# A change to a kernel

A Trainium2 kernel in raw Bass. Each change is traced through the code before it is run; then its result is given, and at the end why.

## The inputs

From the reference program:

~~~python
kernel_name = 'mk_gnn_preln_d4_gnn_r8_7b6047'
~~~

The reference program's inputs, by name, type and shape:

~~~text
x: float32 [6250, 128]
src: int32 [200000]
dst: int32 [200000]
edge_attr_20: float32 [200000, 20]
edge_type_64: int32 [200000]
edge_weight1: float32 [200000, 1]
L0_gnn_W1: float32 [128, 128]
L0_gnn_b1: float32 [128]
L0_gnn_W2: float32 [128, 128]
L0_gnn_b2: float32 [128]
L1_gnn_W_in: float32 [128, 128]
L1_gnn_W_f1: float32 [20, 128]
L1_gnn_b_f1: float32 [128]
L1_gnn_W_f2: float32 [128, 128]
L1_gnn_b_f2: float32 [128]
L1_gnn_W_o1: float32 [128, 128]
L1_gnn_b_o1: float32 [128]
L1_gnn_W_o2: float32 [128, 128]
L1_gnn_b_o2: float32 [128]
L2_gnn_Wl: float32 [128, 128]
L2_gnn_bl: float32 [128]
L2_gnn_Wr: float32 [128, 128]
L2_gnn_br: float32 [128]
L2_gnn_We: float32 [1, 128]
L2_gnn_att: float32 [128]
L2_gnn_bias_out: float32 [128]
L2_gnn_bn_gamma: float32 [128]
L2_gnn_bn_beta: float32 [128]
L3_gnn_rel_embed_weight: float32 [64, 128]
L3_gnn_W: float32 [128, 128]
~~~

## The kernel

This version passes the check below. Parts that the changes do not touch are left out, as marked.

~~~python
from contextlib import ExitStack
import concourse.bass as bass
from concourse import mybir
F32 = mybir.dt.float32
BF16 = mybir.dt.bfloat16
I32 = mybir.dt.int32
ALU = mybir.AluOpType
ACT = mybir.ActivationFunctionType
AX = mybir.AxisListType.X
P = 128
NODES = 6250
D = 128
# ... lines 13 to 19 left out
KG = 4
GE = KG * P
U = 4
NG = (EDGES // GE + 1 + WIN + U - 1) // U * U
# ... lines 24 to 29 left out
RW = 4
# ... lines 31 to 39 left out
NL = NG + 5 * U
# ... lines 41 to 51 left out
        self.counts = {}
# ... lines 53 to 60 left out
def program(nc, x, src, dst, attr, etype, weight, W1, b1, W2, b2, W_in, W_f1, b_f1, W_f2, b_f2,
# ... lines 62 to 64 left out
    def sb(stack, name, shape, dt=F32):
        return stack.enter_context(nc.sbuf_tensor(name, shape, dt))
# ... lines 67 to 72 left out
    with top:
# ... lines 74 to 88 left out
        iota_b = sb(top, "iota_b", [P, P], BF16)
        iota_f, half_less = sb(top, "iota_f", [P, P]), sb(top, "half_less", [P, WP + 1])
        ident = sb(top, "ident", [P, P])
        ident_b = sb(top, "ident_b", [P, P], BF16)
        own_b, far_b = sb(top, "own_b", [P, P], BF16), sb(top, "far_b", [P, P], BF16)
        before = sb(top, "before", [P, P])
        ones = sb(top, "ones", [P, P])
        ones_b = sb(top, "ones_b", [P, P], BF16)
        store = sb(top, "list_store", [P, 14 * NL])
# ... lines 98 to 114 left out
        rel2 = sb(top, "rel2", [P, 2 * D], BF16)
        part_id = sb(top, "part_id", [P, 2])
# ... lines 117 to 124 left out
        k.nc, k.since, k.link, k.chain, k.linked, k.sem, k.sb, k.pb = nc, since, link, chain, linked, sem, sb, pb
# ... lines 126 to 128 left out
        k.iota_b, k.iota_f, k.half_less, k.ident, k.ident_b, k.own_b, k.far_b = iota_b, iota_f, half_less, ident, ident_b, own_b, far_b
        k.pair_lists, k.pair_bases, k.softs, k.wrows, k.gtable = pair_lists, pair_bases, softs, wrows, gtable
        k.before, k.ones, k.ones_b, k.glist, k.gbase = before, ones, ones_b, glist, gbase
        k.gsame = gsame
        k.plan, k.pbase, k.pfresh, k.store = plan, pbase, pfresh, store
# ... lines 134 to 136 left out
        k.rel, k.W_f1, k.b_f1 = rel, W_f1, b_f1
        k.weights, k.rows, k.wide, k.w_f1, k.bf1, k.rel2, k.part_id = weights, rows, wide, w_f1, bf1, rel2, part_id
        k.bf2 = bf2
        k.banks = pb(top, "banks", [P, 8, 512])
        k.psum = [k.banks[:, i, :] for i in range(8)]
# ... lines 142 to 148 left out
        k.near = sb(top, "near", [P, WP, 3 * D], BF16)
# ... lines 150 to 197 left out
def pack_edges(k, kept):
    nc, link, sb = k.nc, k.link, k.sb
# ... lines 200 to 203 left out
    xs, hs, acc, near = k.xs, k.hs, k.acc, k.near
# ... lines 205 to 471 left out
        earlier, owned, attr_out, wt_back, wt_free = sem("earlier"), sem("owned"), sem("attr_out"), sem("wt_back"), sem("wt_free")
# ... lines 473 to 577 left out
        sb = lambda name, shape, dt=F32: k.sb(own, "lists_" + name, shape, dt)
# ... lines 579 to 668 left out
        sb = lambda name, shape: k.sb(own, "sum_" + name, shape)
# ... lines 670 to 853 left out
def fresh_rows(k, near_W, near_bias=None, table_W=None, table_bias=None, rows=None):
# ... lines 855 to 859 left out
    with ExitStack() as own:
        sb = lambda name, shape, dt=F32: k.sb(own, f"{near_W}_{name}", shape, dt)
# ... lines 862 to 865 left out
        turn_ps, near_ps, table_ps = k.psum[0:2], k.psum[2:4], k.psum[4:6]
        spread = lambda b, n: wide[b][:, :].unsqueeze(1).to_broadcast([P, n, D])
# ... lines 868 to 986 left out
def clear(k):
    sems = [*k.stage.values(), *k.rows_in]
# ... lines 989 to 995 left out
class Counts:
    def __init__(self, eng):
        self.eng, self.kept = eng, {}
    def turn(self):
        self.kept = {}
# ... lines 1001 to 1008 left out
        self.sems = [k.stage[name] for name in leads]
# ... lines 1010 to 1012 left out
    def start(self, eng, *sems):
        for sem in sems:
            eng.sem_inc(sem, CREDIT - self.lead[sem.name])
    def wait(self, eng, now, sem, g, a, behind=0):
        eng.wait_ge(sem, now(g, a - behind + 1 + CREDIT - self.lead[sem.name]))
# ... lines 1018 to 1042 left out
def skewed(eng, *stages, counts=None, turn=U, total=NG, exact=False, first=None):
    most = max(lead for lead, _ in stages)
    for n in range(-most, 0):
        for lead, stage in stages:
            if n + lead >= 0:
                stage(0, n + lead)
    if first:
        first()
    whole = (total - 2 * turn) // turn * turn if exact else total
    with eng.Fori(0, whole, turn) as g:
        if counts:
            counts.turn()
        for u in range(turn):
            for lead, stage in stages:
                stage(g, u + lead)
    for n in range(whole, total):
        for lead, stage in stages:
            if n + lead < total:
                stage(0, n + lead)
# ... lines 1062 to 1090 left out
def sum_targets(k):
    nc = k.nc
    LOAD, SENT, FREE = 10, 3, 0
    FETCH, HOT, SUM, ADD = 6, 2, 1, 0
    TAKE, ATTR, HIDDEN, POSITIVE, SOFT, STORE = 10, 7, 6, 5, 1, 0
    S, H = 2 * U, U
    stages = Stages(k, dict(rel_ready=HOT, onehot_ready=HOT, summed=SUM, added=ADD, kept=ADD, attr_turned=ATTR, attrT_ready=ATTR,
# ... lines 1098 to 1102 left out
    wait, start = stages.wait, stages.start
    loads_in, gathered = k.loads_in, k.gathered
    s_load, s_gather = [k.since(x) for x in loads_in], [k.since(x) for x in gathered]
    with ExitStack() as own:
        sb = lambda name, shape, dt=F32: k.sb(own, "t_" + name, shape, dt)
# ... lines 1108 to 1114 left out
        rows, ends, rel = sb("rows", [P, S, KG, RW]), sb("ends", [P, S, KG, RW]), sb("rel", [P, H, KG])
# ... lines 1116 to 1133 left out
        def slot_count(now, g, a, each, base=0):
# ... lines 1135 to 1138 left out
        with nc.Block() as block:
# ... lines 1140 to 1265 left out
            def _(act):
# ... lines 1267 to 1277 left out
                def keep(g, a):
# ... lines 1279 to 1283 left out
                    nc.scalar.activation(k.acc[:, w, 0:D], cur[:, a % U, :].unsqueeze(1), ACT.Copy).then_inc(kept, 1)
# ... lines 1285 to 1293 left out
                def turn_attr(g, a):
# ... lines 1295 to 1298 left out
                    nc.scalar.activation(attr_t[:, a % 2, :], attr_ps[a % 2], ACT.Copy).then_inc(attrT_ready, 1)
                def sizes(g, a):
# ... lines 1301 to 1310 left out
                    if a % U == U - 1:
                        four = slice(u - U + 1, u + 1)
                        wait(act, now, size_ready, g, a)
                        nc.scalar.activation(size[:, four, :], size[:, four, :], ACT.Exp, scale=-1.0).then_inc(exps_ready, U)
                def store(g, a):
# ... lines 1316 to 1327 left out
            def _(pe):
# ... lines 1329 to 1334 left out
                def total(g, a):
# ... lines 1336 to 1339 left out
                    wait(pe, now, added, g, a, 2)
# ... lines 1341 to 1345 left out
                    last.then_inc(summed, 1)
# ... lines 1347 to 1366 left out
def sum_messages(k):
    nc, o = k.nc, 1
    LOAD, HOT, SUM, ADD = 6, 2, 1, 0
    S, H = 2 * U, U
    stages = Stages(k, dict(onehot_ready=HOT, summed=SUM, added=ADD, kept=ADD))
    onehot_ready, summed, added, kept = stages.sems
    wait, start = stages.wait, stages.start
    loads_in, by_pool = k.loads_in, k.gathered
    s_load, s_pool = [k.since(x) for x in loads_in], [k.since(x) for x in by_pool]
    with ExitStack() as own:
        rows, hot = k.sb(own, "m_rows", [P, S, KG, MW]), k.sb(own, "m_hot", [P, H, KG, P])
        cur = k.sb(own, "m_cur", [P, U, D])
        spread = [P, KG, P]
        with nc.Block() as block:
            @block.sync
            def _(sp):
                now = Counts(sp)
                def load(g, a):
                    if a % 2 == 0:
                        wait(sp, now, summed, g, a, S)
# ... lines 1387 to 1393 left out
            def _(pool):
                now = Counts(pool)
                def load(g, a):
                    if a % 2:
                        wait(pool, now, summed, g, a, S)
# ... lines 1399 to 1406 left out
            def _(dve):
# ... lines 1408 to 1411 left out
                def one_hot(g, a):
# ... lines 1413 to 1415 left out
                    wait(dve, now, summed, g, a, H)
# ... lines 1417 to 1420 left out
                def add(g, a):
                    u = a % U
                    wait(dve, now, summed, g, a)
                    wait(dve, now, added, g, a, 1)
                    wait(dve, now, kept, g, a, U)
                    nc.vector.scalar_tensor_tensor(cur[:, u, :], cur[:, (u - 1) % U, :], k.gsame[:, bass.ds(g + a, 1)],
                                                   k.psum[a % 2][:, 0:D], ALU.mult, ALU.add).then_inc(added, 1)
                skewed(dve, (HOT, one_hot), (ADD, add), counts=now, turn=S)
            @block.scalar
            def _(act):
                now = Counts(act)
                start(act, kept)
                def keep(g, a):
                    wait(act, now, added, g, a)
                    act.sem_inc(k.loading, 1)
                    wait(act, now, kept, g, a, 1)
                    act.sem_inc(k.loading, 1)
                    w = window(act, k, o, g + a)
                    nc.scalar.activation(k.acc[:, w, 0:D], cur[:, a % U, :].unsqueeze(1), ACT.Copy).then_inc(kept, 1)
                skewed(act, (ADD, keep), counts=now, turn=S)
            @block.tensor
            def _(pe):
                now = Counts(pe)
                start(pe, summed)
                def total(g, a):
                    u = a % S
                    wait(pe, now, onehot_ready, g, a)
                    wait(pe, now, added, g, a, 2)
# ... lines 1449 to 1451 left out
                    last.then_inc(summed, 1)
# ... lines 1453 to 1455 left out
def filter_messages(k):
    nc = k.nc
    HOT, TURN, FILTER, MESSAGE = 5, 4, 1, 0
    LOAD, SENT, FREE, S = 7, 3, 0, 2 * U
    stages = Stages(k, dict(rel_ready=HOT, onehot_ready=HOT, onehot_turned=TURN, onehotT_ready=TURN, far_ready=FILTER, filter_ready=FILTER,
                            carried=MESSAGE, message_ready=MESSAGE + 1))
    rel_ready, onehot_ready, onehot_turned, onehotT_ready, far_ready, filter_ready, carried, message_ready = stages.sems
    wait, start = stages.wait, stages.start
# ... lines 1464 to 1467 left out
    with ExitStack() as own:
        sb = lambda name, shape, dt=F32: k.sb(own, "f_" + name, shape, dt)
        base, group, same = k.pbase[0], sb("group", [P, NL]), sb("same", [P, NL])
        rows, pos = sb("rows", [P, S, KG, RW]), sb("pos", [P, S, KG], I32)
        rel, hot, hot_t = sb("rel", [P, S, KG]), sb("hot", [P, U, KG, P], BF16), sb("hot_t", [P, U, GE], BF16)
# ... lines 1473 to 1477 left out
        hot_ps, far_ps, filter_ps = k.psum[0].bitcast(BF16)[:, 0:GE], k.psum[4:6], k.psum[6:8]
# ... lines 1479 to 1483 left out
        def slot_count(now, g, a, each, base=0):
            return now(g, base + each * (a // S + 1), each // S)
        with nc.Block() as block:
            @block.sync
            def _(sp):
                now = Counts(sp)
                sp.dma_start(group[:, :], k.pair_bases[0, 1:2, :].broadcast_to([P, NL])).then_inc(planned, 16)
# ... lines 1491 to 1529 left out
            def _(dve):
# ... lines 1531 to 1548 left out
                def one_hot(g, a):
# ... lines 1550 to 1554 left out
                    wait(dve, now, onehot_turned, g, a, U)
# ... lines 1556 to 1558 left out
                def message(g, a):
# ... lines 1560 to 1572 left out
                    for q in range(KG):
                        span = slice(q * D, (q + 1) * D)
# ... lines 1575 to 1587 left out
            def _(act):
# ... lines 1589 to 1600 left out
                def turn(g, a):
                    wait(act, now, onehot_turned, g, a)
                    nc.scalar.activation(hot_t[:, a % U, :], hot_ps, ACT.Copy).then_inc(onehotT_ready, 1)
# ... lines 1604 to 1617 left out
                act.dma_start(k.gbase[:, :], k.bases[1:2, :].broadcast_to([P, NL])).then_inc(list_in, 16)
                act.dma_start(k.plan[1][:, :, :], k.pair_lists[1:2, 0:3, :]).then_inc(list_in, 16)
                act.dma_start(k.pbase[1][:, :], k.pair_bases[1, 0:1, :].broadcast_to([P, NL])).then_inc(list_in, 16)
            @block.tensor
            def _(pe):
# ... lines 1623 to 1625 left out
                def turn(g, a):
                    wait(pe, now, onehot_ready, g, a)
                    wait(pe, now, onehotT_ready, g, a, 1)
                    for q in range(KG):
                        last = nc.tensor.transpose(hot_ps[:, q * P:(q + 1) * P], hot[:, a % U, q, :], k.ident_b[:, :])
                    last.then_inc(onehot_turned, 1)
                def filters(g, a):
# ... lines 1633 to 1635 left out
                    wait(pe, now, onehotT_ready, g, a)
                    for q in range(KG):
                        span = slice(q * P, (q + 1) * P)
# ... lines 1639 to 1652 left out
def near_rows(pe, k, o, g, ps, hot_t, ready, value, stop=True):
# ... lines 1654 to 1661 left out
def gat_edges(k):
    nc, o = k.nc, 0
    LOAD, HERE, WEIGHT, WEIGHED, SENT, FREE = 12, 10, 8, 7, 6, 0
    COLS, KEYS, HOT, NEAR, SCORE, JOIN, MAX, SUM, ADD = 8, 7, 6, 5, 4, 3, 2, 1, 0
    S, H, R = 2 * U, 2 * U, 4 * U
    stages = Stages(k, dict(cols_ready=COLS, keys_spread=KEYS, keys_taken=KEYS, onehotT_ready=HOT, near_ready=NEAR,
                            in1=SCORE, scores=SCORE, joined=JOIN, rested=JOIN, parted=JOIN, parts_turned=JOIN, parts_taken=JOIN,
                            spread=MAX, group_max=MAX, exp_in=MAX,
                            carried=MAX, weighed=MAX, shrink=MAX, prob_turned=MAX, prob_ready=SUM, summed=SUM, added=ADD, kept=ADD))
    (cols_ready, keys_spread, keys_taken, onehotT_ready, near_ready, in1, scores, joined, rested, parted, parts_turned, parts_taken,
     spread, group_max, exp_in, carried, weighed, shrink, prob_turned, prob_ready, summed, added, kept) = stages.sems
    wait, start = stages.wait, stages.start
# ... lines 1674 to 1677 left out
    with ExitStack() as own:
        sb = lambda name, shape, dt=F32: k.sb(own, "a_" + name, shape, dt)
        rows, rel = sb("rows", [P, R, KG, RW]), sb("rel", [P, S, KG])
        weight = sb("weight", [P, S, GE], BF16)
        keys, hot_t = sb("keys", [P, 2, GE], BF16), sb("hot_t", [P, H, GE], BF16)
# ... lines 1683 to 1690 left out
        gmax, before, bounded, factor = sb("gmax", [P, 1]), sb("before", [P, U]), sb("bounded", [P, U]), sb("factor", [P, U])
        cur = k.staging[:, 0:U * XW].rearrange("p (u c) -> p u c", u=U)
        prob = sb("prob", [P, 2, GE])
        loads_in, gathered = k.loads_in, k.gathered
        near_ps, spread_ps, prob_ps, key_ps, sum_ps = k.psum[0:2], k.psum[2:4], k.psum[4], k.psum[5], k.psum[6:8]
# ... lines 1696 to 1700 left out
        def slot_count(now, g, a, each, base=0):
# ... lines 1702 to 1704 left out
        with nc.Block() as block:
            @block.sync
            def _(sp):
# ... lines 1708 to 1728 left out
                def free(g, a):
                    sp.wait_ge(summed, pairs_until(sp, k, o, g + a))
# ... lines 1731 to 1747 left out
            def _(dve):
# ... lines 1749 to 1769 left out
                def columns(g, a):
# ... lines 1771 to 1773 left out
                    nc.vector.tensor_scalar(rel[:, a % S, :], flat(row), base[:, bass.ds(g + a, 1)], None, ALU.subtract)\
                        .then_inc(cols_ready, 1)
                def one_hots(g, a):
                    wait(dve, now, keys_taken, g, a)
                    wait(dve, now, spread, g, a, H)
                    nc.vector.tensor_scalar(hot_t[:, a % H, :], keys[:, a % 2, :], k.part_id[:, 0:1], None, ALU.is_equal)\
                        .then_inc(onehotT_ready, 1)
                def meet(g, a):
# ... lines 1782 to 1787 left out
                    wait(dve, now, near_ready, g, a)
                    met = near_ps[b].rearrange("p (q d) -> p q d", d=D)
                    nc.vector.tensor_tensor(met, met, far[:, slot, :, 0:D].rearrange("p a q d -> p (a q) d"), ALU.add).then_inc(in1, 1)
                def score_edges(g, a):
                    b = a % 2
                    wait(dve, now, in1, g, a)
                    for q in range(KG):
                        last = nc.vector.scalar_tensor_tensor(work[:, q, :], near_ps[b][:, q * D:(q + 1) * D], 0.0, att8[:, :], ALU.max,
                                                              ALU.mult, accum_out=raw[:, b, q:q + 1])
                    last.then_inc(scores, 1)
                def join(g, a):
                    b = a % 2
                    wait(dve, now, scores, g, a)
# ... lines 1801 to 1810 left out
                def node_max(g, a):
                    u, b, f = a % U, a % 2, bass.ds(g + a, 1)
                    past = cur[:, (u - 1) % U, D + 1:D + 2]
                    wait(dve, now, exp_in, g, a, 1)
                    wait(dve, now, kept, g, a, U)
                    nc.vector.tensor_scalar(bounded[:, u:u + 1], past, fresh[:, f], -LOW, ALU.add, ALU.min)
                    wait(dve, now, spread, g, a)
                    nc.vector.tensor_reduce(gmax[:, :], spread_ps[b], AX, ALU.max).then_inc(group_max, 1)
                    wait(dve, now, group_max, g, a)
                    nc.vector.scalar_tensor_tensor(cur[:, u, D + 1:D + 2], gmax[:, :], -1.0, bounded[:, u:u + 1], ALU.mult, ALU.min)\
                        .then_inc(exp_in, 1)
                def add(g, a):
                    u, b = a % U, a % 2
                    wait(dve, now, summed, g, a)
                    wait(dve, now, shrink, g, a)
                    wait(dve, now, added, g, a, 1)
                    nc.vector.scalar_tensor_tensor(cur[:, u, 0:D + 1], cur[:, (u - 1) % U, 0:D + 1], factor[:, u:u + 1],
                                                   sum_ps[b][:, 0:D + 1], ALU.mult, ALU.add).then_inc(added, 1)
                skewed(dve, (JOIN, join), (SCORE, meet), (JOIN, rest), (HOT, one_hots), (JOIN, last_rest), (MAX, node_max),
                       (ADD, add), (COLS, columns), (SCORE, score_edges), counts=now, turn=S)
            @block.scalar
            def _(act):
                now = Counts(act)
                start(act, keys_taken, parts_taken, carried, weighed, shrink, prob_ready, kept)
                def take_prob(g, a):
                    b = a % 2
                    wait(act, now, prob_turned, g, a)
                    wait(act, now, summed, g, a, 2)
                    nc.scalar.activation(prob[:, b, :], prob_ps, ACT.Copy).then_inc(prob_ready, 1)
                def take_parts(g, a):
                    b = a % 2
                    wait(act, now, parts_turned, g, a)
                    wait(act, now, spread, g, a, 2)
                    nc.scalar.activation(parts_t[0:3 * KG, b, :], parts_ps[b], ACT.Copy).then_inc(parts_taken, 1)
                def carry(g, a):
                    u = a % U
                    wait(act, now, exp_in, g, a, 1)
                    wait(act, now, shrink, g, a, U)
                    nc.scalar.activation(before[:, u:u + 1], cur[:, (u - 1) % U, D + 1:D + 2], ACT.Identity,
                                         bias=fresh[:, bass.ds(g + a, 1)]).then_inc(carried, 1)
                def take_keys(g, a):
                    wait(act, now, keys_spread, g, a)
                    wait(act, now, onehotT_ready, g, a, 2)
                    nc.scalar.activation(keys[:, a % 2, :], key_ps, ACT.Copy).then_inc(keys_taken, 1)
                def weigh(g, a):
                    u, b = a % U, a % 2
                    wait(act, now, exp_in, g, a)
                    nc.scalar.activation(prob_t[:, b, :], spread_ps[b], ACT.Exp, bias=cur[:, u, D + 1:D + 2]).then_inc(weighed, 1)
                    wait(act, now, added, g, a, U)
                    wait(act, now, carried, g, a)
                    nc.scalar.activation(factor[:, u:u + 1], before[:, u:u + 1], ACT.Exp, scale=-1.0,
                                         bias=cur[:, u, D + 1:D + 2]).then_inc(shrink, 1)
                def keep(g, a):
                    wait(act, now, added, g, a)
                    act.sem_inc(k.loading, 1)
                    wait(act, now, kept, g, a, 1)
                    act.sem_inc(k.loading, 1)
                    w = pair_window(act, k, o, g + a)
                    nc.scalar.activation(k.acc[:, w, 0:D + 2], cur[:, a % U, 0:D + 2].unsqueeze(1), ACT.Copy).then_inc(kept, 1)
                skewed(act, (SUM, take_prob), (MAX, carry), (KEYS, take_keys), (MAX, weigh), (JOIN, take_parts), (ADD, keep),
                       counts=now, turn=S)
            @block.tensor
            def _(pe):
                now = Counts(pe)
                start(pe, keys_spread, near_ready, parts_turned, spread, prob_turned, summed)
                def spread_keys(g, a):
                    u = a % S
                    wait(pe, now, cols_ready, g, a)
                    wait(pe, now, keys_taken, g, a, 1)
                    for q in range(KG):
                        last = nc.tensor.matmul(key_ps[:, q * P:(q + 1) * P], top_half(rel[:, u, q:q + 1]), k.ident_b[:, :],
                                                start=True, stop=True)
                    last.then_inc(keys_spread, 1)
                def rows_near(g, a):
                    b, h = a % 2, a % H
# ... lines 1886 to 1889 left out
                    wait(pe, now, scores, g, a, 2)
                    wait(pe, now, onehotT_ready, g, a)
                    for q in range(KG):
                        span = near_ps[b][:, q * D:(q + 1) * D]
                        for i in range(3):
                            nc.tensor.matmul(span, hot_t[:, h, q * P:(q + 1) * P], flat(k.near[:, w, i * D:(i + 1) * D]), start=i == 0, stop=False)
                        last = nc.tensor.matmul(span, flat(weight[:, slot, q:GE:KG]), term[:, :], start=False, stop=True)
                    last.then_inc(near_ready, 1)
                def turn_parts(g, a):
# ... lines 1899 to 1901 left out
                    columns = score[:, b, :, :].rearrange("p i q -> p (i q)").bitcast(BF16)[:, 1:6 * KG:2]
                    nc.tensor.matmul(parts_ps[b], columns, k.ident_b[:, :], start=True, stop=True).then_inc(parts_turned, 1)
                def spreads(g, a):
                    b = a % 2
                    nc.tensor.matmul(spread_ps[b], k.far_b[:, :], k.ones_b[:, 0:1].to_broadcast([P, GE]), start=True, stop=False,
                                     skip_group_check=True)
                    nc.tensor.matmul(spread_ps[b], k.own_b[:, :], hot_t[:, a % H, :], start=False, stop=False, skip_group_check=True)
# ... lines 1909 to 1912 left out
                    last.then_inc(spread, 1)
                def turn_prob(g, a):
                    b = a % 2
                    wait(pe, now, weighed, g, a)
                    for q in range(KG):
                        last = nc.tensor.transpose(prob_ps[:, q * P:(q + 1) * P], prob_t[:, b, q * P:(q + 1) * P], k.ident[:, :])
                    last.then_inc(prob_turned, 1)
                def sums(g, a):
                    b = a % 2
                    slot = bass.ds(slot_of(pair_group(pe, k, o, g + a)), 1)
                    wait(pe, now, prob_ready, g, a)
                    wait(pe, now, added, g, a, 2)
                    for q in range(KG):
                        last = nc.tensor.matmul(sum_ps[b][:, 0:D + 1], prob[:, b, q * P:(q + 1) * P], flat(far[:, slot, q, 0:D + 1]),
                                                start=q == 0, stop=q == KG - 1)
                    last.then_inc(summed, 1)
                skewed(pe, (MAX, spreads), (SUM, sums), (KEYS, spread_keys), (NEAR, rows_near), (JOIN, turn_parts), (MAX, turn_prob),
                       counts=now, turn=S)
    for u in range(S):
        k.since.passed(16 * len(range(u, NGA, S)), loads_in[u])
        k.since.passed(16 * KG * len(range(u, NGA, S)), gathered[u])
def relation(k):
# ... lines 1935 to 1946 stand in the diff
    XW = D + 4
    with ExitStack() as own:
# ... lines 1949 to 1962 stand in the diff
        def slot_count(now, g, a, each, base=0):
            return now(g, base + each * (a // S + 1), each // S)
        def rows_count(now, g, a):
            return now(g, 16 * (a // U + 1), 16 // U)
        with nc.Block() as block:
            @block.sync
            def _(sp):
                now = Counts(sp)
                sp.sem_inc(rows_free, S)
                def load(g, a):
                    sp.dma_start(rows[:, a % R, :, :],
                                 k.mrec[bass.ds((g + a) * GE, GE), M_SRC:MW].bitcast(I32).rearrange("(p q) c -> p q c", q=KG))\
                        .then_inc(k.rows_in[a % U], 16)
                def here(g, a):
                    sp.wait_ge(k.rows_in[a % U], rows_count(now, g, a))
# ... lines 1978 to 1981 left out
                def free(g, a):
                    sp.wait_ge(summed, pairs_until(sp, k, o, g + a))
                    sp.sem_inc(rows_free, 1)
                skewed(sp, (FREE, free), (LOAD, load), (HERE, here), (SENT, send), counts=now, turn=R, total=NGA, exact=True)
            @block.gpsimd
            def _(pool):
                now = Counts(pool)
                def gather(g, a):
                    u = a % S
                    pool.wait_ge(k.rows_in[a % U], rows_count(now, g, a))
                    pool.wait_ge(rows_free, now(g, a + 1))
                    pool.sem_inc(k.begun, 1)
                    for q in range(KG):
                        pool.indirect_dma_start(
                            far[:, u, q, 0:D], None, k.table[:, :],
                            bass.IndirectOffsetOnAxis(ap=rows[:, a % R, q, M_DST - M_SRC:M_DST - M_SRC + 1], axis=0))\
                            .then_inc(gathered[u], 16)
                skewed(pool, (SENT, gather), counts=now, turn=R, total=NGA, exact=True)
            @block.vector
            def _(dve):
                now = Counts(dve)
# ... lines 2003 to 2009 stand in the diff
                    dve.wait_ge(records_in, in_order(group))
                    row = lambda c: flat(rows[:, bass.ds(slot_of(group, R), 1), :, c - M_SRC])
                    nc.vector.tensor_scalar(rel[:, u, :], row(M_SRC), base[:, f], None, ALU.subtract)
                    nc.vector.tensor_copy(kind[:, u, :], row(M_TYPE)).then_inc(cols_ready, 1)
                    nc.vector.tensor_scalar(hide[:, u, :], row(M_BASE), base[:, f], -BIG, ALU.not_equal, ALU.mult)
# ... lines 2015 to 2023 stand in the diff
                    group = pair_group(dve, k, o, g + a)
                    slot = bass.ds(slot_of(group), 1)
                    dve.wait_ge(rows_here, in_order(group))
                    wait(dve, now, edge_term, g, a)
                    wait(dve, now, scores, g, a, 1)
                    for q in range(KG):
                        last = nc.vector.scalar_tensor_tensor(
                            work[:, q, :], near_ps[b][:, q * D:(q + 1) * D], 1.0, flat(far[:, slot, q, 0:D]), ALU.mult, ALU.mult,
                            accum_out=raw[:, q:q + 1])
                    last.then_inc(edge_dot, 1)
                    wait(dve, now, edge_dot, g, a)
                    wait(dve, now, weighed, g, a, S)
                    nc.vector.tensor_tensor(score[:, u, :], raw[:, :], hide[:, u, :], ALU.add).then_inc(masked, 1)
                    wait(dve, now, masked, g, a)
                    wait(dve, now, spread, g, a, S)
                    nc.vector.tensor_reduce(peak[:, u:u + 1], score[:, u, :], AX, ALU.max).then_inc(scores, 1)
                def running_max(g, a):
                    u, f = a % S, bass.ds(g + a, 1)
                    past = cur[:, (u - 1) % S, D + 1:D + 2]
                    wait(dve, now, exp_in, g, a, 1)
# ... lines 2044 to 2062 stand in the diff
                    wait(dve, now, shrink, g, a)
# ... lines 2064 to 2075 stand in the diff
                    nc.scalar.activation(keys[:, a % 2, :, :], key_ps, ACT.Copy).then_inc(keys_taken, 1)
                def terms(g, a):
                    b = a % 2
                    wait(act, now, near_ready, g, a)
                    nc.scalar.activation(near_ps[b], near_ps[b], ACT.Tanh).then_inc(edge_term, 1)
                def exps(g, a):
                    u = a % S
                    wait(act, now, exp_in, g, a)
                    wait(act, now, prob_ready, g, a, S)
                    nc.scalar.activation(prob[:, u, :], score[:, u, :], ACT.Exp, bias=cur[:, u, D + 1:D + 2]).then_inc(weighed, 1)
# ... lines 2086 to 2091 stand in the diff
                    wait(act, now, kept, g, a, 1)
# ... lines 2093 to 2103 stand in the diff
                    wait(pe, now, keys_taken, g, a, 1)
                    for i, col in enumerate((rel, kind)):
                        for q in range(KG):
                            last = nc.tensor.matmul(key_ps[:, i, q * P:(q + 1) * P], top_half(col[:, u, q:q + 1]), k.ident_b[:, :],
                                                    start=True, stop=True)
                    last.then_inc(keys_spread, 1)
                def near(g, a):
                    h, b = a % H, a % 2
                    w = pair_window(pe, k, o, g + a)
                    wait(pe, now, onehotT_ready, g, a)
                    wait(pe, now, scores, g, a, 2)
                    for q in range(KG):
                        span = slice(q * P, (q + 1) * P)
# ... lines 2117 to 2131 stand in the diff
                    slot = bass.ds(slot_of(pair_group(pe, k, o, g + a)), 1)
                    wait(pe, now, prob_ready, g, a)
                    wait(pe, now, added, g, a, 2)
                    for q in range(KG):
# ... lines 2136 to 2142 stand in the diff
    staged, based, bent, multiplied, shifted, sized, lifted, rooted, freed, renewed, high = (k.node[x] for x in names)
    s, a, h, m, f, z, l, q, e, r, g0 = (k.since(k.node[x]) for x in names)
    NB = len(BLOCKS)
    bias, gamma, beta = (k.wide[n][0] for n in ("bias_out", "bn_g", "bn_b"))
    all_banks = k.banks[:, :, :].rearrange("p b c -> p (b c)")
    sum_ps, square_ps = all_banks[:, 0:5 * D], all_banks[:, 1024:1024 + 5 * D]
    at = lambda ps, i: ps[:, 0:4 * D] if i < NB - 1 else ps[:, 4 * D:5 * D]
    wide = lambda t, n: t[:, :].unsqueeze(1).to_broadcast([P, n, D])
    assert BLOCKS[-1][1] == 1 and all(n == 4 for _, n in BLOCKS[:-1])
    with ExitStack() as own:
        mean, scale, square = k.sb(own, "bn_mean", [P, D]), k.sb(own, "bn_scale", [P, D]), k.sb(own, "bn_square", [P, 2, 4 * D])
        over = k.stat[0]
        with nc.Block() as block:
            @block.vector
            def _(dve):
                k.link(dve, nc.vector.tensor_scalar(over[:, :], acc[:, 0:WIN, D], 1e-16, None, ALU.add))
# ... lines 2159 to 2171 left out
                k.link(dve, nc.vector.tensor_reduce(mean[:, :], sum_ps.rearrange("p (v d) -> p d v", d=D), AX, ALU.add))
# ... lines 2173 to 2179 left out
                k.link(dve, nc.vector.tensor_reduce(scale[:, :], square_ps.rearrange("p (v d) -> p d v", d=D), AX, ALU.add))
                nc.vector.tensor_scalar(scale[:, :], scale[:, :], 1.0 / NODES, 1e-5, ALU.mult, ALU.add).then_inc(rooted, 1)
                dve.wait_ge(rooted, q + 2)
                k.link(dve, nc.vector.reciprocal(scale[:, :], scale[:, :]))
                k.link(dve, nc.vector.tensor_tensor(scale[:, :], scale[:, :], gamma[:, :], ALU.mult))
                dve.wait_ge(freed, e + NB)
                for step in range(NB + 2):
                    if step < NB:
                        w, n = BLOCKS[step]
                        nc.vector.tensor_tensor(hs[:, w:w + n, :], hs[:, w:w + n, :], wide(scale, n), ALU.mult).then_inc(high, 1)
# ... lines 2190 to 2201 left out
            def _(act):
                for i in range(NB):
# ... lines 2204 to 2208 left out
                    else:
                        last.then_inc(sized, 1)
                        act.wait_ge(sized, z + 1)
                        nc.scalar.activation(hs[:, w, :], hs[:, w, :], ACT.Copy, scale=k.valid[:, :]).then_inc(bent, 1)
                for i in range(NB):
# ... lines 2214 to 2216 left out
                    nc.scalar.activation(by_window(square[:, i % 2, :], n), hs[:, w:w + n, :], ACT.Square,
                                         scale=1.0 if i < NB - 1 else k.valid[:, :]).then_inc(sized, 1)
                act.wait_ge(rooted, q + 1)
                nc.scalar.activation(scale[:, :], scale[:, :], ACT.Sqrt).then_inc(rooted, 1)
            @block.tensor
            def _(pe):
                for i in range(NB):
                    w, n = BLOCKS[i]
                    pe.wait_ge(bent, h + i + 1)
                    nc.tensor.matmul(at(sum_ps, i), k.ones[:, :], hs[:, w:w + n, :].rearrange("p w d -> p (w d)"),
# ... lines 2227 to 2240 left out
def plain_rows(k):
# ... lines 2242 to 2245 left out
    with ExitStack() as own:
        mean2, gap, var, root, shift = (k.sb(own, "plain_" + n, [P, WIN]) for n in ("mean2", "gap", "var", "root", "shift"))
        rest = k.sb(own, "plain_rest", [P, 2, 4 * D])
        with nc.Block() as block:
# ... lines 2250 to 2258 left out
            def _(dve):
# ... lines 2260 to 2268 left out
                for i in range(NB):
                    w, n = BLOCKS[i]
                    hi, mid, lo = (k.near[:, w:w + n, p * D:(p + 1) * D] for p in range(3))
# ... lines 2272 to 2277 left out
            def _(act):
# ... lines 2279 to 2281 left out
                for i in range(NB):
                    w, n = BLOCKS[i]
                    for v in range(w, w + n):
                        last = nc.scalar.activation(hs[:, v, :], xs[:, v, :], ACT.Relu, bias=shift[:, v:v + 1], scale=root[:, v:v + 1])
                    last.then_inc(normed, 1)
            @block.gpsimd
            def _(pool):
                for i in range(NB):
                    w, n = BLOCKS[i]
                    pool.wait_ge(normed, n0 + i + 1)
                    nc.gpsimd.tensor_copy(k.near[:, w:w + n, 0:D], hs[:, w:w + n, :]).then_inc(high, 1)
# ... lines 2293 to 2295 left out
def relation_nodes(k):
# ... lines 2297 to 2301 left out
    with ExitStack() as own:
# ... lines 2303 to 2305 left out
        with nc.Block() as block:
            @block.vector
            def _(dve):
                nc.vector.tensor_reduce(col[:, :], acc[:, 0:WIN, D + 1], AX, ALU.min).then_inc(rooted, 1)
                dve.wait_ge(based, a + 1)
                nc.vector.tensor_reduce(row[:, :], k.psum[0][0:1, 0:P], AX, ALU.min).then_inc(rooted, 1)
# ... lines 2312 to 2337 left out
            def _(act):
                act.wait_ge(rooted, q + 3)
                nc.scalar.activation(stat[0][:, :], stat[0][:, :], ACT.Exp).then_inc(rooted, 1)
                for step in range(NB + 1):
                    if step < NB:
# ... lines 2343 to 2345 left out
                        nc.scalar.activation(turn_sb[:, step % 2, 0:n], turn_ps[step % 2][:, 0:n], ACT.Copy).then_inc(turned_sb, 1)
                    i = step - 1
                    if i >= 0:
# ... lines 2349 to 2351 left out
                        nc.scalar.activation(low[:, i % 2, 0:n], out_ps[i % 2][:, 0:n], ACT.Copy, scale=0.2).then_inc(bent, 1)
            @block.tensor
            def _(pe):
                pe.wait_ge(rooted, q + 1)
                nc.tensor.transpose(k.psum[0][0:1, 0:P], col[:, :], k.ident[:, :]).then_inc(based, 1)
                pe.wait_ge(rooted, q + 2)
                nc.tensor.matmul(k.psum[1][:, 0:1], k.ones[0:1, :], row[:, :], start=True, stop=True).then_inc(based, 1)
# ... lines 2359 to 2408 left out
~~~

## The check

Each version is built for the chip and then run in the instruction-level simulator with its race detector on. The run must end, and the outputs must be finite and agree with the reference within bounds. A version can fail by a data race, a semaphore race, a deadlock, NaN or inf, wrong values, a read of memory that it has not written, or a refusal by the build. The simulator fills memory that was never written with NaN and refuses most reads of bytes that still belong to an earlier tile.

## Change 1, to the kernel above

~~~diff
--- before.py
+++ after.py
@@ -1935,12 +1935,12 @@
     nc, o = k.nc, 1
     LOAD, HERE, SENT, FREE = 12, 10, 5, 0
     COLS, KEYS, HOT, NEAR, SCORE, MAX, WEIGH, ADD = 7, 6, 5, 4, 3, 2, 1, 0
-    S, H, R = 2 * U, 4, 4 * U
+    S, H, R = 2 * U, 2 * U, 4 * U
     stages = Stages(k, dict(cols_ready=COLS, keys_spread=KEYS, keys_taken=KEYS, onehotT_ready=HOT, near_ready=NEAR, edge_term=NEAR, edge_dot=SCORE, masked=SCORE, scores=SCORE,
-                            spread=MAX, group_max=MAX, exp_in=MAX, weighed=MAX, shrink=MAX, prob_ready=WEIGH, summed=WEIGH,
+                            onehot_turned=MAX, spread=MAX, group_max=MAX, exp_in=MAX, weighed=MAX, shrink=MAX, prob_ready=WEIGH, summed=WEIGH,
                             added=ADD, kept=ADD))
-    (cols_ready, keys_spread, keys_taken, onehotT_ready, near_ready, edge_term, edge_dot, masked, scores, spread, group_max, exp_in,
-     weighed, shrink, prob_ready, summed, added, kept) = stages.sems
+    (cols_ready, keys_spread, keys_taken, onehotT_ready, near_ready, edge_term, edge_dot, masked, scores, onehot_turned, spread, group_max,
+     exp_in, weighed, shrink, prob_ready, summed, added, kept) = stages.sems
     wait, start = stages.wait, stages.start
     records_in, rows_here, rows_free = (k.stage[n] for n in ("records_in", "rows_here", "rows_free"))
     base, fresh = k.pbase[o], k.pfresh[o]
@@ -1949,14 +1949,15 @@
         sb = lambda name, shape, dt=F32: k.sb(own, "r_" + name, shape, dt)
         rows, keys = sb("rows", [P, R, KG, MW - M_SRC], I32), sb("keys", [P, 2, 2, GE], BF16)
         rel, hide, kind = sb("rel", [P, S, KG]), sb("hide", [P, S, KG]), sb("kind", [P, S, KG])
-        hot_t, kind_t = sb("hot_t", [P, H, GE], BF16), sb("kind_t", [P, H, GE], BF16)
+        hot_t, kind_t = sb("hot_t", [P, H, GE], BF16), sb("kind_t", [P, U, GE], BF16)
         far = sb("far", [P, S, KG, XW])
         work, raw, score, peak = sb("work", [P, KG, D]), sb("raw", [P, KG]), sb("score", [P, S, KG]), sb("peak", [P, S])
         gmax, before, factor = sb("gmax", [P, 1]), sb("before", [P, S]), sb("factor", [P, S])
-        prob, share = sb("prob", [P, S, KG]), sb("share", [P, 2, KG, P])
+        prob, share = sb("prob", [P, S, KG]), k.store[:, 10 * NL:10 * NL + 2 * GE].rearrange("p (b q c) -> p b q c", b=2, q=KG)
         cur = sb("cur", [P, S, XW])
         loads_in, gathered = k.loads_in, k.gathered
-        near_ps, sum_ps, peak_ps, key_ps = k.psum[0:2], k.psum[2:4], k.psum[4:6], k.banks[:, 6:8, :]
+        near_ps, sum_ps, peak_ps, key_ps = k.psum[0:2], k.psum[2:4], k.psum[4], k.banks[:, 6:8, :]
+        hot_ps = k.psum[5].bitcast(BF16)[:, 0:GE]
         top_half = lambda col: col.bitcast(BF16)[:, 1:2].to_broadcast([P, P])
         flat = lambda t: t.rearrange("p a c -> p (a c)")
         s_load, s_gather = [k.since(x) for x in loads_in], [k.since(x) for x in gathered]
@@ -2003,7 +2004,7 @@
                 k.link(dve, nc.vector.memset(cur[:, :, :], 0.0))
                 k.link(dve, nc.vector.memset(cur[:, :, D + 1:D + 2], -LOW))
                 k.link(dve, nc.vector.memset(far[:, :, :, D:XW], 1.0))
-                start(dve, cols_ready, onehotT_ready, edge_dot, masked, scores, group_max, exp_in, prob_ready, added)
+                start(dve, cols_ready, onehotT_ready, edge_dot, masked, scores, group_max, exp_in, added)
                 def columns(g, a):
                     u, f = a % S, bass.ds(g + a, 1)
                     group = pair_group(dve, k, o, g + a)
@@ -2015,9 +2016,10 @@
                 def one_hots(g, a):
                     h, b = a % H, a % 2
                     wait(dve, now, keys_taken, g, a)
-                    wait(dve, now, near_ready, g, a, H)
+                    wait(dve, now, onehot_turned, g, a, H)
+                    wait(dve, now, near_ready, g, a, U)
                     nc.vector.tensor_scalar(hot_t[:, h, :], keys[:, b, 0, :], k.part_id[:, 0:1], None, ALU.is_equal)
-                    nc.vector.tensor_scalar(kind_t[:, h, :], keys[:, b, 1, :], k.part_id[:, 1:2], None, ALU.is_equal)\
+                    nc.vector.tensor_scalar(kind_t[:, a % U, :], keys[:, b, 1, :], k.part_id[:, 1:2], None, ALU.is_equal)\
                         .then_inc(onehotT_ready, 1)
                 def score_edges(g, a):
                     u, b = a % S, a % 2
@@ -2044,19 +2046,11 @@
                     wait(dve, now, shrink, g, a, S)
                     nc.vector.tensor_scalar(before[:, u:u + 1], past, fresh[:, f], None, ALU.add)
                     wait(dve, now, spread, g, a)
-                    nc.vector.tensor_reduce(gmax[:, :], peak_ps[a % 2][:, 0:P], AX, ALU.max).then_inc(group_max, 1)
+                    nc.vector.tensor_reduce(gmax[:, :], peak_ps[:, 0:P], AX, ALU.max).then_inc(group_max, 1)
                     wait(dve, now, kept, g, a, S)
                     wait(dve, now, group_max, g, a)
                     nc.vector.scalar_tensor_tensor(cur[:, u, D + 1:D + 2], gmax[:, :], -1.0, past, ALU.mult, ALU.min)\
                         .then_inc(exp_in, 1)
-                def weigh(g, a):
-                    u, b = a % S, a % 2
-                    wait(dve, now, weighed, g, a)
-                    wait(dve, now, summed, g, a, 2)
-                    for q in range(KG):
-                        last = nc.vector.tensor_scalar(share[:, b, q, :], k.iota_b[:, :], rel[:, u, q:q + 1],
-                                                       prob[:, u, q:q + 1], ALU.is_equal, ALU.mult)
-                    last.then_inc(prob_ready, 1)
                 def add(g, a):
                     u, b = a % S, a % 2
                     wait(dve, now, summed, g, a)
@@ -2064,12 +2058,12 @@
                     wait(dve, now, added, g, a, 1)
                     nc.vector.scalar_tensor_tensor(cur[:, u, 0:D + 1], cur[:, (u - 1) % S, 0:D + 1], factor[:, u:u + 1],
                                                    sum_ps[b][:, 0:D + 1], ALU.mult, ALU.add).then_inc(added, 1)
-                skewed(dve, (HOT, one_hots), (ADD, add), (WEIGH, weigh), (SCORE, score_edges), (MAX, running_max), (COLS, columns),
+                skewed(dve, (HOT, one_hots), (ADD, add), (SCORE, score_edges), (MAX, running_max), (COLS, columns),
                        counts=now, turn=S)
             @block.scalar
             def _(act):
                 now = Counts(act)
-                start(act, keys_taken, edge_term, weighed, shrink, kept)
+                start(act, keys_taken, edge_term, weighed, shrink, prob_ready, kept)
                 def take_keys(g, a):
                     wait(act, now, keys_spread, g, a)
                     wait(act, now, onehotT_ready, g, a, 2)
@@ -2086,6 +2080,14 @@
                     wait(act, now, added, g, a, S)
                     nc.scalar.activation(factor[:, u:u + 1], before[:, u:u + 1], ACT.Exp, scale=-1.0,
                                          bias=cur[:, u, D + 1:D + 2]).then_inc(shrink, 1)
+                def share_out(g, a):
+                    u, b = a % S, a % 2
+                    wait(act, now, weighed, g, a)
+                    wait(act, now, onehot_turned, g, a)
+                    wait(act, now, summed, g, a, 2)
+                    for q in range(KG):
+                        last = nc.scalar.activation(share[:, b, q, :], hot_ps[:, q * P:(q + 1) * P], ACT.Copy, scale=prob[:, u, q:q + 1])
+                    last.then_inc(prob_ready, 1)
                 def keep(g, a):
                     wait(act, now, added, g, a)
                     act.sem_inc(k.loading, 1)
@@ -2093,11 +2095,11 @@
                     act.sem_inc(k.loading, 1)
                     w = pair_window(act, k, o, g + a)
                     nc.scalar.activation(k.acc[:, w, 0:D + 2], cur[:, a % S, 0:D + 2].unsqueeze(1), ACT.Copy).then_inc(kept, 1)
-                skewed(act, (KEYS, take_keys), (NEAR, terms), (MAX, exps), (ADD, keep), counts=now, turn=S)
+                skewed(act, (WEIGH, share_out), (KEYS, take_keys), (NEAR, terms), (MAX, exps), (ADD, keep), counts=now, turn=S)
             @block.tensor
             def _(pe):
                 now = Counts(pe)
-                start(pe, keys_spread, near_ready, spread, summed)
+                start(pe, keys_spread, near_ready, onehot_turned, spread, summed)
                 def spread_keys(g, a):
                     u = a % S
                     wait(pe, now, cols_ready, g, a)
@@ -2117,15 +2119,21 @@
                         for part in range(3):
                             nc.tensor.matmul(near_ps[b][:, span], hot_t[:, h, span], k.near[:, w, part * D:(part + 1) * D]
                                              .rearrange("p a d -> p (a d)"), start=part == 0, stop=False)
-                        nc.tensor.matmul(near_ps[b][:, span], kind_t[:, h, span], k.rel2[:, 0:D], start=False, stop=False)
-                        last = nc.tensor.matmul(near_ps[b][:, span], kind_t[:, h, span], k.rel2[:, D:2 * D],
+                        nc.tensor.matmul(near_ps[b][:, span], kind_t[:, a % U, span], k.rel2[:, 0:D], start=False, stop=False)
+                        last = nc.tensor.matmul(near_ps[b][:, span], kind_t[:, a % U, span], k.rel2[:, D:2 * D],
                                                 start=False, stop=True)
                     last.then_inc(near_ready, 1)
+                def turn_hot(g, a):
+                    h = a % H
+                    wait(pe, now, prob_ready, g, a, 1)
+                    for q in range(KG):
+                        last = nc.tensor.transpose(hot_ps[:, q * P:(q + 1) * P], hot_t[:, h, q * P:(q + 1) * P], k.ident_b[:, :])
+                    last.then_inc(onehot_turned, 1)
                 def spreads(g, a):
                     u = a % S
                     wait(pe, now, scores, g, a)
-                    wait(pe, now, group_max, g, a, 2)
-                    nc.tensor.matmul(peak_ps[a % 2][:, 0:P], peak[:, u:u + 1].to_broadcast([P, P]), k.ident[:, :],
+                    wait(pe, now, group_max, g, a, 1)
+                    nc.tensor.matmul(peak_ps[:, 0:P], peak[:, u:u + 1].to_broadcast([P, P]), k.ident[:, :],
                                      start=True, stop=True).then_inc(spread, 1)
                 def sums(g, a):
                     b = a % 2
@@ -2136,7 +2144,7 @@
                         last = nc.tensor.matmul(sum_ps[b][:, 0:D + 1], share[:, b, q, :], flat(far[:, slot, q, 0:D + 1]),
                                                 start=q == 0, stop=q == KG - 1)
                     last.then_inc(summed, 1)
-                skewed(pe, (MAX, spreads), (KEYS, spread_keys), (NEAR, near), (WEIGH, sums), counts=now, turn=S)
+                skewed(pe, (MAX, spreads), (KEYS, spread_keys), (NEAR, near), (WEIGH, sums), (MAX, turn_hot), counts=now, turn=S)
 def normalize_nodes(k):
     nc, xs, hs, acc = k.nc, k.xs, k.hs, k.acc
     names = ("staged", "based", "bent", "multiplied", "shifted", "sized", "lifted", "rooted", "freed", "renewed", "high")
~~~

### Trace

1. Hunks in order.
 - Constants: `H` goes from 4 to `2 * U` = 8. The new stage `onehot_turned=MAX` (lead 2) joins the dict and the unpacking.
 - Buffers: `hot_t` now has 8 slots, `kind_t` has U = 4. `share` becomes a view of `k.store` from column 10*NL. `peak_ps` is bank 4 alone, and `hot_ps` is bank 5 as bf16.
 - VectorE: `prob_ready` leaves `start`, `one_hots` gets a second wait, `peak_ps` is not indexed, and `weigh` is gone.
 - ScalarE: `start` gains `prob_ready`; `share_out` is added and runs first in `skewed`.
 - TensorE: `start` gains `onehot_turned`. `kind_t` is indexed by `a % U`, `turn_hot` is added last, and `spreads` waits for `group_max` with behind 1.

2. Names and credits. The dict order is `scores, onehot_turned, spread, group_max, exp_in, weighed`, and the unpacking reads the same. `filter_messages` already names `onehot_turned`, so a stage of that name exists. `start` adds CREDIT - lead and the wait target is a - behind + 1 + CREDIT - lead. For `onehot_turned` that gives CREDIT-2 at the start and CREDIT-1 after group 0, and a wait for group 0 wants CREDIT-1. For `one_hots` at a = 0, behind 8, the target is CREDIT-9, met at once after `start`. `prob_ready` has one incrementer, ScalarE, which also starts it. Each has one increment per group. Consistent.

3. Does `hot_t` get overwritten too early? `one_hots(8)` writes slot 0. It waits `onehot_turned, g, a, H`, so turn 0 is complete, and `near_ready, g, a, U`, so near(4) is complete and with it near(0), since the Trainium skill's TensorE page states that MATMULs start and complete in program order. Group 19 uses slot 3 and waits turn 11 and near 15. With a turn of 8, slots repeat correctly across loop trips. `kind_t[:, 3]` in group 19 was read by near(15), also waited. Both slots are safe.

4. Does `turn_hot` read `hot_t` before it is written? It waits only `prob_ready`. In trip n TensorE runs spreads(n+2), spread_keys(n+6), near(n+4), sums(n+1), turn_hot(n+2). near(n+2) ran two trips earlier on the same queue and held at `wait(pe, now, onehotT_ready, g, a)` for that group. In the prologue, n = -2 runs turn_hot(0), after near(0) at n = -4. The write is ordered before the read.

5. Bank 5. turn_hot(a) waits `prob_ready, g, a, 1`, which is share_out(a-1)'s last copy; its four activations are on a FIFO engine and the last carries the increment. share_out(a) waits `onehot_turned, g, a`, carried by the last transpose. So TensorE and ScalarE alternate there. `peak_ps` no longer holds bank 5; `key_ps` holds 6 and 7, `near_ps` 0 and 1, `sum_ps` 2 and 3. No other party touches the bank.

6. Bank 4. spreads(a) overwrites it after `group_max, g, a, 1`, the increment on the reduce that reads it. running_max(a) reads after `spread, g, a`. One buffer is enough.

7. Can the new order lock up? In trip n ScalarE runs share_out(n+1), take_keys(n+6), terms(n+4), exps(n+2), keep(n).
 - share_out(n+1) needs weighed(n+1) from its own trip n-1, onehot_turned(n+1) from TensorE trip n-1, and summed(n-1) from trip n-2.
 - TensorE spreads(n+2) needs scores(n+2) and group_max(n+1), both VectorE trip n-1.
 - sums(n+1) needs share_out(n+1), the first ScalarE stage in trip n. turn_hot(n+2) needs the same count.
 - VectorE trip n needs keys_taken(n+5), near_ready(n+1), summed(n) and edge_term(n+3), all trip n-1 or earlier, plus spread(n+2), first in TensorE trip n.
 - ScalarE's needs within trip n, keys_spread(n+6), near_ready(n+4) and exp_in(n+2), come from stages whose own needs are earlier.
 No cycle exists. At n = -1, share_out(0) needs turn 0 and weighed 0, both from n = -2.

8. Waits lost with `weigh`: `weighed, g, a` and `summed, g, a, 2` on VectorE.
 - `score` keeps `weighed, g, a, S`.
 - `before` keeps `shrink, g, a, S`.
 - `cur[:, u, D+1]` keeps `kept, g, a, S`, and shrink covers the two exps that read it as bias.
 - `rel` in columns(n+7) overwrites group n-1's slot, read by spread_keys(n-1) on TensorE. one_hots(n+5) before it on VectorE has held at keys_taken(n+5), which follows keys_spread. `weigh` was the only other reader of `rel`, so its removal loosens nothing.

9. `prob` and `share`. exps(a) writes `prob[:, u, :]` after `prob_ready, g, a, S`, and share_out(a) waits `weighed, g, a` on its own engine before using it as scale. share_out(a) overwrites `share[:, b]` after `summed, g, a, 2`; sums(a) waits `prob_ready, g, a`. Every element of the view's slot is written, 4 * 128 columns, before it is read.

10. Values. `key_ps` carries rel of each edge along the free dim; `hot_t` is one where it equals the partition. Its transpose gives [edge, node], the shape the removed `is_equal` on `iota_b` made. Truncation of rel to bf16 keeps integers 0 to 127 exact, and numbers above stay above 127. Multiplying a 0/1 by fp32 `prob` gives the same `share`.

11. Legality. A bf16 transpose with `ident_b` into a bf16 bank view stands in `filter_messages`; four runs of 128 elements start on 4-byte boundaries, as the Trainium skill's PSUM page requires for pairs of slots. The output is 1024 bytes of one bank. ScalarE may read bf16 from PSUM, and `scale` as a [P, 1] operand stands in `normalize_nodes`. SBUF: hot_t +4 KiB, share -4 KiB, net zero.

12. Is the `k.store` range free? The store has 14 * NL columns, leaving 4 * NL past the start, and 1024 are needed, so NL of at least 256. EDGES and the views in lines 98 to 114 are left out. relation reads `pbase[1]`, `pfresh[1]` and the plan. Two plans of three lists, two pbase and two pfresh would fill exactly 10 NL, with glist, gbase and gsame behind; the deciding lines are left out. The printed `relation` reads none of gbase, gsame or glist.

13. Weighing. The riskiest new access is the `share` write into the store, whose aliasing no printed line settles, though no printed reader in `relation` contradicts it. The next riskiest is `turn_hot` on `hot_t`, closed by near's `onehotT_ready` wait on the same queue and `onehot_turned, g, a, H`. No fault follows from the printed lines, so a pass is forecast.

Verdict before the run: it passes the check (chance of passing: 80 in 100).

### Result

The version passed the check. It also gave the right result on a Trainium2 chip.

## Why change 1 passed

A near version failed with a data race:

~~~text
PsumBankConflict: PSUM bank conflict (core 0): DVE READ(banks) and the earlier PE WRITE(banks) both use PSUM bank 4, partitions 0-31, and nothing orders them: the earlier instruction is PE instruction #34597 and engine DVE is only synchronized with PE instructions through #34593.
Prior Instruction I-27594 :  PE Matmult out=[dt.bfloat16@banks_set+4992:[[8192, 128], [1, 128]]] in=[dt.bfloat16@ident_b_set:[[128, 128], [1, 128]], dt.bfloat16@r_hot_t_set+384:[[4096, 128], [1, 128]]] start_tensor_calc=True stop_tensor_calc=True is_transpose=True tile_size=(128, 128) tile_position=(0, 0)  update:S[onehot_turned]++1
[cut]
~~~

From that version to this one:

~~~diff
--- before.py
+++ after.py
@@ -1957,6 +1957,6 @@
         cur = sb("cur", [P, S, XW])
         loads_in, gathered = k.loads_in, k.gathered
-        near_ps, sum_ps, peak_ps, key_ps = k.psum[0:2], k.psum[2:4], k.psum[4:6], k.banks[:, 6:8, :]
-        hot_ps = [ps[:, 2 * P:4 * P].bitcast(BF16) for ps in peak_ps]
+        near_ps, sum_ps, peak_ps, key_ps = k.psum[0:2], k.psum[2:4], k.psum[4], k.banks[:, 6:8, :]
+        hot_ps = k.psum[5].bitcast(BF16)[:, 0:GE]
         top_half = lambda col: col.bitcast(BF16)[:, 1:2].to_broadcast([P, P])
         flat = lambda t: t.rearrange("p a c -> p (a c)")
@@ -2047,5 +2047,5 @@
                     nc.vector.tensor_scalar(before[:, u:u + 1], past, fresh[:, f], None, ALU.add)
                     wait(dve, now, spread, g, a)
-                    nc.vector.tensor_reduce(gmax[:, :], peak_ps[a % 2][:, 0:P], AX, ALU.max).then_inc(group_max, 1)
+                    nc.vector.tensor_reduce(gmax[:, :], peak_ps[:, 0:P], AX, ALU.max).then_inc(group_max, 1)
                     wait(dve, now, kept, g, a, S)
                     wait(dve, now, group_max, g, a)
@@ -2087,5 +2087,5 @@
                     wait(act, now, summed, g, a, 2)
                     for q in range(KG):
-                        last = nc.scalar.activation(share[:, b, q, :], hot_ps[b][:, q * P:(q + 1) * P], ACT.Copy, scale=prob[:, u, q:q + 1])
+                        last = nc.scalar.activation(share[:, b, q, :], hot_ps[:, q * P:(q + 1) * P], ACT.Copy, scale=prob[:, u, q:q + 1])
                     last.then_inc(prob_ready, 1)
                 def keep(g, a):
@@ -2125,14 +2125,14 @@
                     last.then_inc(near_ready, 1)
                 def turn_hot(g, a):
-                    h, b = a % H, a % 2
-                    wait(pe, now, prob_ready, g, a, 2)
+                    h = a % H
+                    wait(pe, now, prob_ready, g, a, 1)
                     for q in range(KG):
-                        last = nc.tensor.transpose(hot_ps[b][:, q * P:(q + 1) * P], hot_t[:, h, q * P:(q + 1) * P], k.ident_b[:, :])
+                        last = nc.tensor.transpose(hot_ps[:, q * P:(q + 1) * P], hot_t[:, h, q * P:(q + 1) * P], k.ident_b[:, :])
                     last.then_inc(onehot_turned, 1)
                 def spreads(g, a):
                     u = a % S
                     wait(pe, now, scores, g, a)
-                    wait(pe, now, group_max, g, a, 2)
-                    nc.tensor.matmul(peak_ps[a % 2][:, 0:P], peak[:, u:u + 1].to_broadcast([P, P]), k.ident[:, :],
+                    wait(pe, now, group_max, g, a, 1)
+                    nc.tensor.matmul(peak_ps[:, 0:P], peak[:, u:u + 1].to_broadcast([P, P]), k.ident[:, :],
                                      start=True, stop=True).then_inc(spread, 1)
                 def sums(g, a):
@@ -2145,5 +2145,5 @@
                                                 start=q == 0, stop=q == KG - 1)
                     last.then_inc(summed, 1)
-                skewed(pe, (MAX, spreads), (MAX, turn_hot), (KEYS, spread_keys), (NEAR, near), (WEIGH, sums), counts=now, turn=S)
+                skewed(pe, (MAX, spreads), (KEYS, spread_keys), (NEAR, near), (WEIGH, sums), (MAX, turn_hot), counts=now, turn=S)
 def normalize_nodes(k):
     nc, xs, hs, acc = k.nc, k.xs, k.hs, k.acc
~~~

The place most easily broken is PSUM banks 4 and 5. The transposes of `turn_hot` need PSUM that VectorE's maximum and ScalarE's copies do not touch at the same moment.

In the near version `hot_ps` was cut from the upper half of each `peak_ps` bank. After `spreads`, TensorE went on to `turn_hot` in the same bank, while VectorE reduced `peak_ps[a % 2][:, 0:P]`, having waited, of TensorE's writes to that bank, only for `spread`. The message shows this: the DVE READ and the PE WRITE with `is_transpose=True` and `update:S[onehot_turned]++1` share bank 4, and DVE "is only synchronized with PE instructions through #34593", before transpose #34597. Disjoint columns do not help: the PSUM page of the Trainium skill makes bank and quadrant the unit of collision.

Here `peak_ps` is `k.psum[4]` and `hot_ps` is `k.psum[5].bitcast(BF16)[:, 0:GE]`. Bank 4 then alternates between `spreads` and the reduce through `spread` and `wait(pe, now, group_max, g, a, 1)`. Bank 5 alternates between `turn_hot` and `share_out` through `onehot_turned` and `wait(pe, now, prob_ready, g, a, 1)`. With one buffer each, the behind counts fell from 2 to 1. `turn_hot` also moved behind `sums` in the TensorE order.

The trace in hindsight. The forecast was right. Steps 5 and 6 decided it: one bank per reader, each handed back by a wait with behind 1. No step overturns the verdict, but two are inexact. Step 1 says `one_hots` gets a second wait, where the diff gives it a third beside `keys_taken` and `near_ready`. Step 7's list of ScalarE's needs within trip n leaves out `added` for group n, which `keep(n)` awaits from VectorE's `add(n)` in the same trip; `add(n)` itself needs `summed` and `shrink` of group n from earlier trips, so there is still no cycle. Recounted: `onehot_turned` starts at CREDIT-2 and group 0 wants CREDIT-1; `hot_t` grows from 4 to 8 KiB per partition, `kind_t` stays at 4 KiB, and 4 KiB of `share` moves into the store. Step 12 rested on left-out lines: the split of 10 NL was a guess, and the passing run settles the doubt for the simulator, while the chip's right result supports it there.

To carry over. When a change puts a new TensorE output in PSUM, check by bank, not by columns, which engine reads that bank under a semaphore that an earlier TensorE instruction raised, and lower the behind count when two buffers become one.
